# A change to a kernel

A Trainium2 kernel in raw Bass. Each change is traced through the code before it is run; then its result is given, and at the end why.

## The inputs

From the reference program:

~~~python
kernel_name = 'mk_decoder_postln_d2_seqx_r8_8a3c34'
~~~

The reference program's inputs, by name, type and shape:

~~~text
x: float32 [16, 128, 128]
ctx_2048: float32 [16, 128, 256]
mask_BxS2_fk1: float32 [16, 128]
L0_attn_norm_w: float32 [4, 128]
L0_attn_norm_b: float32 [4, 128]
L0_attn_in_proj_w: float32 [4, 512, 128]
L0_attn_conv_w: float32 [4, 256, 4]
L0_attn_conv_b: float32 [4, 256]
L0_attn_x_proj_w: float32 [4, 40, 256]
L0_attn_dt_proj_w: float32 [4, 256, 8]
L0_attn_dt_proj_b: float32 [4, 256]
L0_attn_A_log: float32 [4, 256, 16]
L0_attn_D: float32 [4, 256]
L0_attn_out_proj_w: float32 [4, 128, 256]
L0_attn_normf_w: float32 [128]
L0_attn_normf_b: float32 [128]
L0_xattn_W_src: float32 [256, 256]
L0_xattn_b_src: float32 [256]
L0_xattn_W_tgt: float32 [128, 128]
L0_xattn_b_tgt: float32 [128]
L0_xattn_W_out: float32 [128, 256]
L0_xattn_b_out: float32 [128]
L0_ffn_wqkv: float32 [2, 128, 1536]
L0_ffn_q_scale: float32 [2, 64]
L0_ffn_k_scale: float32 [2, 64]
L0_ffn_wo: float32 [2, 512, 128]
L0_ffn_ln_g: float32 [2, 128]
L0_ffn_ln_b: float32 [2, 128]
L0_ffn_w1: float32 [2, 128, 682]
L0_ffn_b1: float32 [2, 682]
L0_ffn_w2: float32 [2, 341, 128]
L0_ffn_b2: float32 [2, 128]
L1_attn_w_attn: float32 [384, 128]
L1_attn_b_attn: float32 [384]
L1_attn_w_proj: float32 [128, 128]
L1_attn_b_proj: float32 [128]
L1_xattn_Wq: float32 [128, 1024]
L1_xattn_Wkv: float32 [256, 2048]
L1_xattn_null_kv: float32 [2, 64]
L1_xattn_Wout: float32 [1024, 128]
L1_xattn_ln_scale: float32 [128]
L1_xattn_ln_bias: float32 [128]
L1_ffn_ln_g: float32 [128]
L1_ffn_ln_b: float32 [128]
L1_ffn_w1: float32 [512, 128]
L1_ffn_w2: float32 [128, 512]
~~~

## The kernel

This version passes the check below. Parts that the changes do not touch are left out, as marked.

~~~python
from contextlib import ExitStack
import numpy as np
import concourse.bass as bass
from concourse import mybir
ALU = mybir.AluOpType
ACT = mybir.ActivationFunctionType
F32 = mybir.dt.float32
BF16 = mybir.dt.bfloat16
U16 = mybir.dt.uint16
U32 = mybir.dt.uint32
AX = mybir.AxisListType
P = 128
NB = 16
T = 128
C = 128
BANK = 512
QB = 4
QT = QB * T
SEM_BASE = 140
NEG = -1e30
ML = 4
MD = 256
MC = MD // P
DS = 16
DR = 8
XPM = 2 * DS + DR
M_IN = 0
M_XP = M_IN + 2 * MD
M_DT = M_XP + MC * XPM
M_CB = M_DT + MD
M_DB = M_CB + MC
M_NW = M_DB + MC
M_NB = M_NW + 1
M_AL = M_NB + 1
M_WP = M_AL + MC * DS
M_D = M_WP
M_OUT = M_D + MC
M_W = M_OUT + MC * C
TINY = 2.0 ** -6
def quadratic():
    quad = 1.0 / 3 - 3.0 / 8 * TINY
    root = quad ** 0.5
# ... lines 43 to 48 left out
    def sb(self, name, shape, dt=F32):
        return self.ctx.enter_context(self.nc.sbuf_tensor(f"{self.tag}_{name}", shape, dt))
# ... lines 51 to 67 left out
def ln_stats(dve, chain, tiles, stats, mv, mv_ready):
    for j, t in enumerate(tiles):
        last = dve.bn_stats(stats[:, j, :], t)
    chain.link(last)
    for j in range(len(tiles)):
        last = dve.bn_aggr(mv[:, j, :], stats[:, j, :])
    last.then_inc(mv_ready, 1)
def ln_rstd(pool, n, mv, rstd, neghalf, eps, mv_ready, count, pool_step, pool_count, rstd_ready):
    pool.wait_ge(mv_ready, count)
    pool.tensor_scalar(rstd[:, 0:n], mv[:, 0:n, 1], eps, None, ALU.add).then_inc(pool_step, 1)
    pool.wait_ge(pool_step, pool_count)
    pool.tensor_tensor(rstd[:, 0:n], rstd[:, 0:n], neghalf[:, 0:n], ALU.pow).then_inc(rstd_ready, 1)
def ln_apply(dve, srcs, outs, mv, rstd):
    for j, (s, o) in enumerate(zip(srcs, outs)):
        last = dve.tensor_scalar(o, s, mv[:, j, 0:1], rstd[:, j:j + 1], ALU.subtract, ALU.mult)
    return last
class Weights:
    def __init__(self, nc, ctx, tag, w_dram, rows_dram=None):
        self.tag, self.w_dram, self.rows_dram = tag, w_dram, rows_dram
        self.W = ctx.enter_context(nc.sbuf_tensor(tag + "_W", [P, w_dram.shape[1]], F32))
# ... lines 88 to 90 left out
    def start(self, sp):
        sp.dma_start(self.W[:, :], self.w_dram).then_inc(self.loaded, 16)
# ... lines 93 to 113 left out
                dve.wait_ge(loaded, 64)
                dve.tensor_copy(k["identb"][:, :], k["ident"][:, :]).then_inc(cast, 1)
                dve.tensor_copy(k["masks"][:, :], stage[:, :]).then_inc(cast, 1)
                dve.tensor_copy(k["R"][:, :, :], k["X"][:, :, :]).then_inc(cast, 1)
        s.barrier()
def mamba_phase(nc, k, w_dram, taps_dram, next_weights):
    R, ident, neghalf = k["R"], k["ident"], k["neghalf"]
    NQ = NB // QB
# ... lines 122 to 128 stand in the diff
    H_SLOTS = 6
# ... lines 130 to 136 stand in the diff
        taps = s.sb("taps", [P, MC, 4, P])
        convw = s.sb("convw", [P, MC, 4, P])
        v = s.sb("v", [XPM, QT])
        ab = s.sb("ab", [P, MC, QT])
        rl = s.sb("rl", [P, MC, QT])
        se = s.sb("se", [P, MC, QT])
        small = s.sb("small", [P, MC, QT])
        center = s.sb("center", [P, QB])
        zs = s.sb("zs", [P, 3, MC, QT])
        u = s.sb("u", [P, 3, MC, QT])
        dt = s.sb("dt", [P, 2, MC, QT])
        dtu1 = s.sb("dtu1", [P, 2, QT])
        dBu1 = s.sb("dBu1", [P, 4, QT])
        rows = s.sb("rows", [P, SLOTS, 2, 2 * QT])
        A = s.sb("A", [P, 2, MC, DS])
        dA0 = s.sb("dA0", [P, 3, QT])
# ... lines 153 to 159 stand in the diff
        ps = s.banks()
# ... lines 161 to 167 stand in the diff
        term_of = lambda g: ps[:, D0_BANK, :] if g % MC == 0 else dBu1[:, g // MC % 4, :]
# ... lines 169 to 187 stand in the diff
            return RING * j + n + (j if n > OUT_AFTER else max(j - 1, 0))
        def ring_bank(n):
            return ps[:, RING_BANKS[(n - 1) % 2], :]
        def given(eng, n):
# ... lines 192 to 197 stand in the diff
                bank = ar.fill(pe)
                for b in range(QB):
                    ins = pe.transpose(bank[:, b * T:(b + 1) * T], xn[:, b, :], ident[:, :])
# ... lines 201 to 207 stand in the diff
                    held[0] = ar.fill(pe)
                ins = pe.matmul(held[0], convw[:, c, tap, :], hT[:, :, tap:tap + T], start=(tap == 0), stop=(tap == 3))
                if tap == 3:
                    ins.then_inc(q["a_done"], 1)
            elif w == "xp":
# ... lines 213 to 226 stand in the diff
                act.copy(zs[:, three, i, :], given(act, taken(j, 2 + i))).then_inc(q["a_used"], 1)
            elif w == "gate":
                act.wait_ge(q["a_used"], taken(j, 1 + MC))
# ... lines 230 to 245 stand in the diff
                act.activation(se[:, i, :], ab[:, i, :], ACT.Exp, scale=-1.0).then_inc(q["se_ready"], 1)
            elif w == "square":
                act.wait_ge(q["se_ready"], MC * j + i + 1)
                act.wait_ge(q["relu_ready"], MC * j + i + 1)
                act.activation(ring_bank(taken(j, 7 + i)), se[:, i, :], ACT.Square, scale=quadratic()[0], bias=k["vertex"][:, :]).then_inc(q["square_ready"], 1)
                act.activation(small[:, i, :], se[:, i, :], ACT.Relu, scale=-1.0, bias=k["tiny"][:, :]).then_inc(q["small_ready"], 1)
            elif w == "decay" and j % NQ == NQ - 1:
                decay(act, (j + 1) // NQ)
            elif w == "log":
                if j >= 1:
                    act.wait_ge(q["dA0_ready"], DS * j)
                    act.wait_ge(q["dA1_ready"], DS * j)
                act.activation(dt[:, to, i, :], se[:, i, :], ACT.Ln, bias=1.0).then_inc(q["log_ready"], 1)
            elif w == "apply":
                act.wait_ge(q["center_ready"], j + 1)
                for b in range(QB):
                    ins = act.activation(xn[:, b, :], R[:, quad * QB + b, :], ACT.Identity, bias=center[:, b:b + 1], scale=rstd[:, b:b + 1])
                ins.then_inc(q["xn_ready"], 1)
# ... lines 264 to 270 stand in the diff
            elif w == "dtu" and i == 1:
                pool.wait_ge(q["dt_ready"], MC * j + MC)
                pool.wait_ge(q["a_used"], taken(j, 1 + 2 * MC))
                pool.tensor_tensor(dtu1[:, to, :], dt[:, to, 1, :], u[:, three, 1, :], ALU.mult).then_inc(q["dtu1_ready"], 1)
        def ahead_vector(dve, ch, w, i, j, to, three, quad, first=False):
            tiles = [R[:, quad * QB + b, :] for b in range(QB)]
            if w == "stats":
                ln_stats(dve, ch, tiles, stats, mv, q["mv_ready"])
            elif w == "center":
                dve.wait_ge(q["rstd_ready"], j + 1)
                dve.wait_ge(q["mv_ready"], j + 1)
                for b in range(QB):
                    ins = dve.tensor_scalar(center[:, b:b + 1], mv[:, b, 0:1], rstd[:, b:b + 1], -1.0, ALU.mult, ALU.mult)
                ins.then_inc(q["center_ready"], 1)
            elif w == "series":
                dve.wait_ge(q["square_ready"], MC * j + i + 1)
                bank = ring_bank(taken(j, 7 + i))
                ch.link(dve.scalar_tensor_tensor(bank, bank, quadratic()[2], se[:, i, :], ALU.add, ALU.mult))
            elif w == "pick":
                dve.wait_ge(q["log_ready"], MC * j + i + 1)
                dve.wait_ge(q["small_ready"], MC * j + i + 1)
                dve.copy_predicated(dt[:, to, i, :], small[:, i, :].bitcast(U32), ring_bank(taken(j, 7 + i))).then_inc(q["a_used"], 1)
            elif w == "add":
                dve.wait_ge(q["a_used"], taken(j, 7 + i))
                dve.wait_ge(q["relu_ready"], MC * j + i + 1)
                dve.tensor_tensor(dt[:, to, i, :], dt[:, to, i, :], rl[:, i, :], ALU.add).then_inc(q["dt_ready"], 1)
            elif w == "dtu" and i == 0:
                dve.wait_ge(q["dt_ready"], MC * j + 1)
                dve.wait_ge(q["a_used"], taken(j, 1 + 2 * MC))
                if not first:
                    dve.wait_ge(q["dbu0_done"], DS * (j + 1))
                dve.tensor_tensor(ps[:, DTU0_BANK, :], dt[:, to, 0, :], u[:, three, 0, :], ALU.mult).then_inc(q["dtu0_ready"], 1)
        in_order = [w for turn in sorted(AHEAD) for w in AHEAD[turn]]
        def decay(act, layer):
# ... lines 305 to 315 stand in the diff
            src = rows_dram[half, :, :].rearrange("(k n) t -> k n t", k=2)[:, pair:pair + 2, :].rearrange("k n t -> k (n t)")
            sp.dma_start(rows[:, chunk % SLOTS, :, :], src.partition_broadcast(P)).then_inc(rows_in[chunk % SLOTS], 16)
        def rows_there(eng, g):
            chunk = g // STEPS
            if chunk >= 2:
                eng.wait_ge(rows_in[chunk % SLOTS], 16 * (chunk // SLOTS + (chunk % SLOTS >= 2)))
        def rows_free(sp, chunk):
            sp.wait_ge(q["dbu0_done"], DS // NC * (chunk - SLOTS + 1))
            sp.wait_ge(q["dbu1_done"], DS // NC * (chunk - SLOTS + 1))
            sp.wait_ge(q["hc_done"], STEPS * (chunk - SLOTS + 1))
        def stage_rows(sp, half):
            sp.dma_start(rows_dram[half, :, :], v[0:2 * DS, :]).then_inc(q["staged"], 16)
        def all_layers():
# ... lines 329 to 343 stand in the diff
            with nc.Block(no_gpsimd_drain=True) as block:
                @block.sync
                def _(sp):
                    def load_late(layer):
                        sp.dma_start(Ws[:, :], w_dram[bass.ds(layer, 1), :, M_WP:M_W].rearrange("l p w -> (l p) w")).then_inc(q["ws_loaded"], 16)
                    load_late(0)
# ... lines 350 to 357 stand in the diff
                            load_late(layer)
                        if quad == 1 and m == 0 and layer == ML - 1:
                            next_weights.start(sp)
                        if chunk >= SLOTS:
                            rows_free(sp, chunk)
                        load_rows(sp, chunk, f % 2)
                        if m == NC - 1 and f < ahead:
                            sp.wait_ge(q["a_used"], taken(f, 6))
# ... lines 366 to 368 left out
                    sp.wait_ge(q["ws_loaded"], 16 * ML)
                @block.vector
                def _(dve):
                    ch = Chain(dve, q["dve_step"])
                    def input_term(g):
                        f, i = divmod(g, NK)
# ... lines 375 to 385 left out
                            dve.wait_ge(q["hc_done"], g - H_SLOTS + 1)
                        dve.tensor_tensor_scan(h[:, g % H_SLOTS, :], decay_of(g), term_of(g), 0.0, ALU.mult, ALU.add).then_inc(q["scan_done"], 1)
                    def output(f, c):
                        if f % NQ == 0 and c == 0:
                            dve.wait_ge(q["ws_loaded"], 16 * (f // NQ + 1))
                        dve.wait_ge(q["acc_done"], NK * (f + 1) - MC + c + 1)
                        dve.scalar_tensor_tensor(ps[:, c, :], u[:, f % 3, c, :], Ws[:, M_D - M_WP + c:M_D - M_WP + c + 1], ps[:, c, :], ALU.mult, ALU.add).then_inc(q["skipped"], 1)
                    def gate(f, c):
# ... lines 394 to 417 stand in the diff
                    def input_term(g):
                        f, i = divmod(g, NK)
                        if i % STEPS == 1:
                            rows_there(pool, g)
                        if i == 1 and f >= 1:
                            pool.wait_ge(q["dtu1_ready"], f)
                        if g // MC >= 4:
# ... lines 425 to 428 left out
                    for g in range(END):
# ... lines 430 to 432 left out
                        if g >= 6:
                            pool.wait_ge(q["acc_done"], g - 5)
                        pool.tensor_tensor(hc[:, g % 6, :], h[:, g % H_SLOTS, :], row_of(g, 1), ALU.mult).then_inc(q["hc_done"], 1)
                        if g % MC == 0 and g + 5 < END:
                            input_term(g + 5)
                        for w, i, j in prepared(g):
                            if w != "convw" or j % NQ == NQ - 1:
                                ahead_pool(pool, w, i, j, (j + 1) % 2, (j + 1) % 3)
                @block.scalar
                def _(act):
                    def decays(g):
                        f, i = divmod(g, NK)
                        if f and i == 0 and f % NQ == 0:
                            act.wait_ge(q["A_ready"], f // NQ)
                        if i < MC and f >= 1:
                            act.wait_ge(q["dt_ready"], MC * (f - 1) + i + 1)
                        behind = 3 * MC if g % MC == 0 else 2 * MC
                        if g >= behind:
                            act.wait_ge(q["scan_done"], g - behind + 1)
                        act.activation(tokens(decay_of(g))[:, :, 1:T], tokens(dt[:, f % 2, g % MC, :])[:, :, 1:T],
# ... lines 453 to 463 stand in the diff
                        for w, i, j in prepared(g):
                            if w == "hT" and j % NQ == NQ - 1:
                                act.wait_ge(q["w_loaded"], 32 * ((j + 1) // NQ))
                            ahead_scalar(act, w, i, j, (j + 1) % 2, (j + 1) % 3, (j + 1) % NQ)
                @block.tensor
                def _(pe):
                    ar = Ring(ps, RING_BANKS, q["a_done"], q["a_used"])
                    def summed(g):
                        f, i = divmod(g, NK)
                        pe.wait_ge(q["hc_done"], g + 1)
                        if f >= 1 and i < MC:
                            pe.wait_ge(q["y_ready"], MC * (f - 1) + i + 1)
                        pe.matmul(ps[:, g % MC, :], ident[:, :], hc[:, g % 6, :], start=(i < MC), stop=(i >= NK - MC)).then_inc(q["acc_done"], 1)
                    def project(f):
                        if f % NQ == 0:
                            pe.wait_ge(q["ws_loaded"], 16 * (f // NQ + 1))
                        pe.wait_ge(q["y_ready"], MC * (f + 1))
                        bank = ar.fill(pe)
# ... lines 482 to 484 left out
                        ins.then_inc(q["a_done"], 1)
                    for g in range(END + PROJECT_AT + 1):
                        if g >= NK and g % NK == PROJECT_AT:
                            project(g // NK - 1)
                        if LAG <= g < END + LAG:
                            summed(g - LAG)
                        for w, i, j in prepared(g):
                            if w == "in" and j % NQ == NQ - 1 and i == 0:
                                pe.wait_ge(q["w_loaded"], 32 * ((j + 1) // NQ))
                            if w == "conv" and j % NQ == NQ - 1 and i == 0:
                                pe.wait_ge(q["convw_ready"], (j + 1) // NQ)
                            ahead_tensor(pe, ar, w, i, j, (j + 1) % 2, (j + 1) % 3)
            s.barrier()
        with nc.Block(no_gpsimd_drain=True) as block:
            @block.sync
            def _(sp):
                load_ahead(sp, 0)
                sp.wait_ge(q["w_loaded"], 32)
                sp.wait_ge(q["a_used"], taken(0, 6))
# ... lines 504 to 510 left out
            def _(dve):
                dve.memset(hT[:, :, 0:3], 0.0).then_inc(q["init"], 1)
                dve.memset(dA0[:, :, :].rearrange("p s (b t) -> p s b t", b=QB)[:, :, :, 0:1], 0.0).then_inc(q["init"], 1)
                for bank in DECAY1_BANKS:
                    dve.memset(tokens(ps[:, bank, :])[:, :, 0:1], 0.0).then_inc(q["init"], 1)
                dve.wait_ge(q["w_loaded"], 32)
# ... lines 517 to 525 left out
            def _(act):
                act.wait_ge(q["w_loaded"], 32)
                decay(act, 0)
# ... lines 529 to 531 left out
            def _(pe):
                ar = Ring(ps, RING_BANKS, q["a_done"], q["a_used"])
                pe.wait_ge(q["w_loaded"], 32)
                for w, i in in_order:
                    if w == "conv" and i == 0:
                        pe.wait_ge(q["convw_ready"], 1)
                    ahead_tensor(pe, ar, w, i, 0, 0, 0)
        s.barrier()
        all_layers()
class Ring:
    def __init__(self, ps, banks, done, used):
        self.ps, self.banks, self.done, self.used, self.n = ps, banks, done, used, 0
    def fill(self, pe):
        if self.n >= len(self.banks):
            pe.wait_ge(self.used, self.n - len(self.banks) + 1)
        self.n += 1
        return self.ps[:, self.banks[(self.n - 1) % len(self.banks)], :]
# ... lines 549 to 556 left out
ATT_SEMS = "scores_done scores_used probs_ready pt_done pt_used pv_done o_used".split()
# ... lines 558 to 560 left out
        bank = ps[:, score_banks[h % NS], :]
# ... lines 562 to 585 left out
        bank = ps[:, O_BANKS[slot], 0:QB * G * (dh + 1)].rearrange("p (b g d) -> p b g d", b=QB, g=G)
# ... lines 587 to 601 left out
def att_scalar(act, q, ps, a, H, scale, width, others=None):
    def to_sbuf(h):
# ... lines 604 to 606 left out
        act.copy(a["pT"][:, h % 2, :], ps[:, PT_BANKS[h % 2], :]).then_inc(q["pt_used"], 1)
    for h in range(H):
        act.wait_ge(q["scores_used"], h + 1)
        pr = a["prob"][:, h % NPR, :, 0:width]
        act.activation(pr, pr, ACT.Exp, scale=scale).then_inc(q["probs_ready"], 1)
# ... lines 612 to 616 left out
def att_vector(dve, chain, q, ps, a, H, dh, G, null=None, score_banks=(0, 1, 6), others=None):
    NS = len(score_banks)
    def finish(i):
# ... lines 620 to 623 left out
        if null is not None:
            dve.wait_ge(q["null_out"], i + 1)
            chain.link(dve.tensor_tensor(a["otmp"][:, :, :, :], o, null["part"][:, i % 2, :, :].unsqueeze(2), ALU.add))
# ... lines 627 to 629 left out
        dve.tensor_tensor(out, o[:, :, :, 0:dh], bc(a["rec"][:, :, 0:G].unsqueeze(3), [P, QB, G, dh]), ALU.mult).then_inc(q["o_used"], 1)
    done = 0
    for h in range(H):
# ... lines 633 to 638 left out
        if null is not None:
            dve.wait_ge(q["a_used"], null["at"](h))
# ... lines 641 to 643 left out
        if null is not None:
            if h >= NPR:
                dve.wait_ge(q["null_out"], h - NPR + 1)
            dve.tensor_tensor(a["prob"][:, h % NPR, :, T:T + 1], null["scores"][:, :, h:h + 1], mx.unsqueeze(2), ALU.subtract)
        dve.tensor_tensor(a["prob"][:, h % NPR, :, 0:T], s, bc(mx.unsqueeze(2), [P, QB, T]), ALU.subtract).then_inc(q["scores_used"], 1)
# ... lines 649 to 654 left out
def att_buffers(s, H, dh, G, width=T):
    return dict(
        qT=s.sb("qT", [P, H * dh // P, QT]), kz=s.sb("kz", [P, H, QT]), vo=s.sb("vo", [P, QB, H, dh + 1]),
        prob=s.sb("prob", [P, NPR, QB, width]), pT=s.sb("pT", [P, 2, QT]), mx=s.sb("mx", [P, 2, QB]),
        rec=s.sb("rec", [P, QB, G]), osb=s.sb("osb", [P, QB, H * dh]), oT=s.sb("oT", [P, H * dh // P, QT]),
    )
def attention_phase(nc, k, d, kind):
    X, ident, neghalf = k["X"], k["ident"], k["neghalf"]
    H, dh, G = dict(cross0=(8, 16, 4), causal=(16, 8, 8), cross1=(16, 64, 1))[kind]
    scale = float(dh) ** -0.5
# ... lines 665 to 672 left out
    with ExitStack() as ctx:
# ... lines 674 to 678 left out
        xT = s.sb("xT", [P, QT])
        kT = s.sb("kT", [P, QT])
        res = s.sb("res", [P, QB, C])
        stats = s.sb("stats", [P, QB, 6])
        mv = s.sb("mv", [P, QB, 2])
        rstd = s.sb("rstd", [P, QB])
        ctq = s.sb("ctq", [P, 2, QT]) if KC == 2 else None
# ... lines 686 to 710 left out
        if kind == "cross1":
            a_ring = lambda: Ring(ps, (6, 7), q["a_done"], q["a_used"])
            hs = BANK // dh
            def schedule(now, before):
# ... lines 715 to 734 left out
        def load_context(sp, quad):
            sp.dma_start(ctq[:, :, :], d["ctx"][:, :, bass.ds(quad * QT, QT)]).then_inc(q["ctx_loaded"], 16)
            if kind == "cross0":
                sp.dma_start(mrow[:, :], d["mask_r"][bass.ds(quad * QT, QT)].partition_broadcast(P)).then_inc(q["ctx_loaded"], 16)
        with nc.Block(no_gpsimd_drain=True) as block:
# ... lines 740 to 753 left out
            def _(dve):
                dve.memset(a["vo"][:, :, :, dh:dh + 1], 1.0).then_inc(q["init"], 1)
                if kind == "cross1":
# ... lines 757 to 761 left out
                    dve.tensor_tensor(by_head(qn[:, :]), by_head(wq), bc(nk[:, :].unsqueeze(1), [P, H, dh]), ALU.mult).then_inc(q["dve_step"], 1)
# ... lines 763 to 769 left out
        def run(quad, now, before, more=False):
            norms = (2 if kind == "cross1" else 1) if before else 0
            if kind == "cross1":
                order, work, at = schedule(now, before)
                null["at"] = lambda h: at[("n", 0)]
            with nc.Block(no_gpsimd_drain=True) as block:
                ahead = [] if before else d["ahead"]
                if KC == 2 and more or ahead:
                    @block.sync
                    def _(sp):
# ... lines 780 to 788 left out
                        else:
                            sp.wait_ge(q["a_used"], max(n for w, n in at.items() if w[0] in "kv"))
# ... lines 791 to 798 left out
                if kind == "cross1":
                    @block.tensor
                    def _(pe):
                        ar = a_ring()
                        def do(w):
                            c = w[1]
                            if w[0] == "n":
                                pe.wait_ge(q["a_used"], at[("x", 0)])
                            if w[0] == "o":
                                pe.wait_ge(q["o_used"], 2 * c + 2)
                            if w[0] == "y":
                                if ar.n:
                                    pe.wait_ge(q["a_used"], ar.n)
# ... lines 812 to 833 left out
                            ins.then_inc(q["a_done"], 1)
# ... lines 835 to 837 left out
                        def before_scores(h):
                            if h % 2 == 0:
                                pe.wait_ge(q["a_used"], at[("q", h // 2)])
                            if h == 0 and before:
                                pe.wait_ge(q["d_used"], 1)
                        def before_values(h):
                            if h % hs == 0:
                                pe.wait_ge(q["a_used"], at[("v", QB - 1, h // hs)])
# ... lines 846 to 850 left out
                    def _(act):
                        ar = a_ring()
# ... lines 853 to 876 left out
                else:
                    @block.tensor
                    def _(pe):
                        ar, dr = a_ring(), d_ring()
                        if before:
                            project_out(pe, dr.fill(pe)).then_inc(q["d_done"], 1)
# ... lines 883 to 888 left out
                        ins.then_inc(q["a_done"], 1)
# ... lines 890 to 898 left out
                        pe.matmul(kring.fill(pe), wq, xT[:, :], start=True, stop=True).then_inc(kring.done, 1)
# ... lines 900 to 904 left out
                        ar.drained(pe)
# ... lines 906 to 917 left out
                        ins.then_inc(q["a_done"], 1)
                    if now:
                        @block.scalar
                        def _(act):
                            ar = a_ring()
                            act.copy(xT[:, :], ar.take(act)).then_inc(q["a_used"], 1)
                            if kind == "causal":
                                act.activation(kT[:, :], ar.take(act), ACT.Identity, bias=bk).then_inc(q["a_used"], 1)
                                act.activation(a["qT"][:, 0, :], ar.take(act), ACT.Identity, bias=bq).then_inc(q["a_used"], 1)
                            att_scalar(act, q, ps, a, H, scale, width)
                            act.copy(a["oT"][:, 0, :], ar.take(act)).then_inc(q["a_used"], 1)
                @block.gpsimd
                def _(pool):
                    def norm(j):
                        ln_rstd(pool, QB, mv, rstd, neghalf, 1e-6 if j + 1 < norms else 1e-5, q["mv_ready"], j + 1, q["pool_step"], j + 1, q["rstd_ready"])
                    if kind == "cross1" and now:
                        for h in range(H):
# ... lines 935 to 937 left out
                            pool.tensor_tensor(null["part"][:, h % 2, :, :], bc(a["prob"][:, h % NPR, :, T:T + 1], [P, QB, dh + 1]),
                                               bc(nv[:, :].unsqueeze(1), [P, QB, dh + 1]), ALU.mult).then_inc(q["null_out"], 1)
# ... lines 940 to 945 left out
                def _(dve):
                    ch = Chain(dve, q["dve_step"])
                    dr = d_ring()
                    tiles = [res[:, b, :] for b in range(QB)]
                    last = quad * QB - QB if now else quad * QB
                    outs = [X[:, bass.ds(last + b, 1), :].rearrange("p b c -> p (b c)") for b in range(QB)] if before else None
                    if now:
                        dve.tensor_copy(xq[:, :, :], X[:, bass.ds(quad * QB, QB), :]).then_inc(q["xq_ready"], 1)
# ... lines 954 to 996 left out
                    if kind != "cross1":
                        def split(h):
                            dve.tensor_scalar(a["kz"][:, h, :], kT[:, :], head(h), None, ALU.mult).then_inc(q["kz_ready"], 1)
# ... lines 1000 to 1030 left out
def join_phase(nc, k, tag, normf_dram=None):
    X, R, neghalf = k["X"], k["R"], k["neghalf"]
    NQ = NB // QB
    own = normf_dram is not None
    first = NQ if own else 0
    with ExitStack() as ctx:
# ... lines 1037 to 1039 left out
        stats = s.sb("stats", [P, 2 * NB, 6])
        mv = s.sb("mv", [P, 2 * NB, 2])
        rstd = s.sb("rstd", [P, 2 * NB])
        q = {n: s.sem(n) for n in "loaded dve_step pool_step mv_ready rstd_ready normed weighed joined".split()}
        quad = lambda a, n: a[:, n * QB:(n + 1) * QB]
        tiles = lambda a, n: [a[:, n * QB + b, :] for b in range(QB)]
        order = ([("S", 0), ("S", 1), ("A", 0), ("S", 2), ("A", 1), ("S", 3), ("A", 2), ("J", 0), ("A", 3)] if own else [("J", 0)])
        order += [("J", 1), ("B", 0), ("J", 2), ("B", 1), ("J", 3), ("B", 2), ("B", 3)]
        with nc.Block(no_gpsimd_drain=True) as block:
# ... lines 1049 to 1054 left out
            def _(dve):
                ch = Chain(dve, q["dve_step"])
                def normed(n, at, srcs, outs):
                    dve.wait_ge(q["rstd_ready"], at + 1)
                    dve.wait_ge(q["mv_ready"], at + 1)
                    return ln_apply(dve, srcs, outs, quad(mv, at), quad(rstd, at))
                for w, n in order:
                    if w == "S":
                        ln_stats(dve, ch, tiles(R, n), quad(stats, n), quad(mv, n), q["mv_ready"])
                    elif w == "A":
                        normed(n, n, tiles(R, n), tiles(t, n)).then_inc(q["normed"], 1)
# ... lines 1066 to 1070 left out
                    else:
                        normed(n, first + n, tiles(t, n), tiles(X, n)).then_inc(q["joined"], 1)
            @block.gpsimd
            def _(pool):
# ... lines 1075 to 1077 left out
                for w, n in order:
# ... lines 1079 to 1081 left out
                    elif w == "A":
# ... lines 1083 to 1086 left out
                        pool.tensor_tensor(quad(t, n), quad(t, n), bc(nf[:, 0:1, :], [P, QB, C]), ALU.mult).then_inc(q["pool_step"], 1)
                        pool.wait_ge(q["pool_step"], step)
                        pool.tensor_tensor(quad(t, n), quad(t, n), bc(nf[:, 1:2, :], [P, QB, C]), ALU.add).then_inc(q["weighed"], 1)
        s.barrier()
FL, FH, FD, FHID, FHC = 2, 8, 64, 341, 3
# ... lines 1092 to 1097 left out
def local_phase(nc, k, w_dram, rows_dram, rot_dram):
# ... lines 1099 to 1101 left out
    with ExitStack() as ctx:
        s = Scope(nc, ctx, "f")
        W = s.sb("W", [P, F_W])
# ... lines 1105 to 1114 left out
        hT = s.sb("hT", [P, QT])
# ... lines 1116 to 1121 left out
        stats = s.sb("stats", [P, QB, 6])
        mv = s.sb("mv", [P, QB, 2])
        rstd = s.sb("rstd", [P, QB])
# ... lines 1125 to 1173 left out
        def run(quad, now, before):
# ... lines 1175 to 1179 left out
            with nc.Block(no_gpsimd_drain=True) as block:
                @block.tensor
                def _(pe):
                    ar, dr = a_ring(), d_ring()
                    def turn(tile_of):
# ... lines 1185 to 1187 left out
                        ins.then_inc(q["a_done"], 1)
                    for w, i in steps:
                        if w == "S1":
                            pe.wait_ge(q["xq_ready"], 1)
                            pe.matmul(dr.fill(pe)[:, 0:QB * C // 2], shift[:, :], xq[:, :, C // 2:], start=True, stop=True).then_inc(q["d_done"], 1)
# ... lines 1193 to 1197 left out
                        elif w == "P":
# ... lines 1199 to 1201 left out
                            pe.matmul(ar.fill(pe), xT[:, b * T:(b + 1) * T], wqkv[:, n, :], start=True, stop=True).then_inc(q["a_done"], 1)
# ... lines 1203 to 1241 left out
                def _(act):
                    ar = a_ring()
# ... lines 1244 to 1293 left out
                def _(dve):
# ... lines 1295 to 1307 left out
                    tiles = [hn[:, b, :] for b in range(QB)]
# ... lines 1309 to 1369 left out
QH = 512
QHC = QH // P
MAGIC = 12582912.0
def quantile_position(n):
    at = np.float32(1.0 - 0.005) * np.float32(n - 1)
# ... lines 1375 to 1377 left out
def abs_quantile(nc, k, s, tag, a, n, buf, small, ones, ps):
# ... lines 1379 to 1386 left out
    W = 256
    PIECE = min(NM, 2560)
# ... lines 1389 to 1396 left out
    with nc.Block(no_gpsimd_drain=True) as block:
# ... lines 1398 to 1425 left out
        def _(dve):
# ... lines 1427 to 1429 left out
            def total_of(values, scale):
                for c in range(pieces):
                    at = slice(c * PIECE, (c + 1) * PIECE)
# ... lines 1433 to 1494 left out
def quantised_mlp_phase(nc, k, weights, out):
    X, ident, neghalf = k["X"], k["ident"], k["neghalf"]
    N1, N2 = NB * T, QHC * NB * T
    with ExitStack() as ctx:
        s = Scope(nc, ctx, "q")
        W = weights.W
# ... lines 1501 to 1505 left out
        NQ = NB // QB
        xq = s.sb("xq", [P, NQ, QB, C])
        hT = s.sb("hT", [P, NQ, QT])
# ... lines 1509 to 1513 left out
        small.update(base=s.sb("base", [P, QHC]), lower=s.sb("lower", [P, QHC]), word=s.sb("word", [P, 2], U16),
                     mask=s.sb("mask", [P, 1], mybir.dt.uint32))
# ... lines 1516 to 1518 left out
        stats = s.sb("stats", [P, NB, 6])
        mv = s.sb("mv", [P, NB, 2])
        rstd = s.sb("rstd", [P, NB])
# ... lines 1522 to 1552 left out
        with nc.Block(no_gpsimd_drain=True) as block:
            @block.vector
            def _(dve):
                ch = Chain(dve, q["dve_step"])
                def apply(n):
# ... lines 1558 to 1578 left out
            def _(act):
                for n in range(NQ):
                    act.wait_ge(q["turned_done"], n + 1)
                    act.activation(hT[:, n, :], ps[:, n, :], ACT.Identity,
                                   bias=W[:, 2 * QH + 1:2 * QH + 2], scale=W[:, 2 * QH:2 * QH + 1]).then_inc(q["hT_ready"], 1)
# ... lines 1584 to 1610 left out
        with nc.Block(no_gpsimd_drain=True) as block:
            @block.vector
            def _(dve):
# ... lines 1614 to 1621 left out
                def normalised(n):
                    dve.wait_ge(q["rstd_ready"], n + 1)
                    dve.wait_ge(q["mv_ready"], n + 1)
                    tiles = [X[:, n * QB + b, :] for b in range(QB)]
# ... lines 1626 to 1659 left out
def program(nc, ins, out):
    with ExitStack() as ctx:
        sb = lambda n, shape, dt=F32: ctx.enter_context(nc.sbuf_tensor(n, shape, dt))
        k = dict(
            X=sb("X", [P, NB, C]), R=sb("R", [P, NB, C]), ident=sb("ident", [P, P]), shift=sb("shift", [P, P]),
# ... lines 1665 to 1683 left out
def layouts(i):
# ... lines 1685 to 1701 left out
    xp = i["L0_attn_x_proj_w"].transpose(0, 2, 1)
# ... lines 1703 to 1749 left out
    decay = ((hd + f(0.4 * FD)) / f(1.4 * FD))[None, :] ** power[:, None]
# ... lines 1751 to 1760 left out
    ins = {n: nc.dram_tensor(f"in_{n}", a.shape, mybir.dt.from_np(a.dtype), kind="ExternalInput").ap() for n, a in arrays.items()}
# ... lines 1762 to 1765 left out
~~~

## The check

Each version is built for the chip and then run in the instruction-level simulator with its race detector on. The run must end, and the outputs must be finite and agree with the reference within bounds. A version can fail by a data race, a semaphore race, a deadlock, NaN or inf, wrong values, a read of memory that it has not written, or a refusal by the build. The simulator fills memory that was never written with NaN and refuses most reads of bytes that still belong to an earlier tile.

## Change 1, to the kernel above

~~~diff
--- before.py
+++ after.py
@@ -122,7 +122,7 @@
     NK = MC * DS
     LAG = 3
     PROJECT_AT = LAG + 8
-    OUT_AT = LAG + 9
+    OUT_AT = LAG + 10
     SLOTS = 4
     STEPS = 2 * MC
     NC = DS // 2
@@ -130,7 +130,7 @@
     rows_dram = nc.dram_tensor("m_rows_dram", [2, 2 * DS, QT], F32)
     with ExitStack() as ctx:
         s = Scope(nc, ctx, "m")
-        Wp = s.sb("Wp", [P, M_WP])
+        Wp = s.sb("Wp", [P, 2, M_WP])
         Ws = s.sb("Ws", [P, M_W - M_WP])
         xn = s.sb("xn", [P, QB, C])
         hT = s.sb("hT", [P, QB, T + 3])
@@ -153,7 +153,6 @@
         h = s.sb("h", [P, H_SLOTS, QT])
         hc = s.sb("hc", [P, 6, QT])
         y = s.sb("y", [P, MC, QT])
-        o = s.sb("o", [P, QT])
         stats = s.sb("stats", [P, QB, 6])
         mv = s.sb("mv", [P, QB, 2])
         rstd = s.sb("rstd", [P, QB])
@@ -161,7 +160,7 @@
         names = ("w_loaded ws_loaded init dve_step exp_neg A_ready pool_step mv_ready rstd_ready xn_ready a_done a_used "
                  "convw_ready staged rows_in0 rows_in1 rows_in2 rows_in3 square_ready abs_ready relu_ready small_ready center_ready se_ready log_ready "
                  "dt_ready dtu0_ready dtu1_ready dbu0_done dbu1_done dA0_ready dA1_ready scan_done hc_done "
-                 "acc_done skipped y_ready out_used ").split()
+                 "acc_done skipped y_ready ").split()
         q = {n: s.sem(n) for n in names}
         DTU0_BANK, D0_BANK, DECAY1_BANKS = 2, 3, (6, 7)
         decay_of = lambda g: dA0[:, g // MC % 3, :] if g % MC == 0 else ps[:, DECAY1_BANKS[g // MC % 2], :]
@@ -169,19 +168,20 @@
         row_of = lambda g, which: rows[:, g // STEPS % SLOTS, which, (g // MC % 2) * QT:(g // MC % 2 + 1) * QT]
         rows_in = [q[f"rows_in{slot}"] for slot in range(SLOTS)]
         RING_BANKS = (4, 5)
-        cols = lambda a, n: Wp[:, a:a + n]
-        inw = cols(M_IN, 2 * MD)
-        xpw = cols(M_XP, MC * XPM).rearrange("p (k c) -> p k c", k=MC)
-        dtw = cols(M_DT, MD)
-        al = cols(M_AL, MC * DS).rearrange("p (k c) -> p k c", k=MC)
+        cols = lambda lay, a, n: Wp[:, lay, a:a + n]
+        inw = [cols(lay, M_IN, 2 * MD) for lay in range(2)]
+        xpw = [cols(lay, M_XP, MC * XPM).rearrange("p (k c) -> p k c", k=MC) for lay in range(2)]
+        dtw = [cols(lay, M_DT, MD) for lay in range(2)]
+        al = [cols(lay, M_AL, MC * DS).rearrange("p (k c) -> p k c", k=MC) for lay in range(2)]
         outw = Ws[:, M_OUT - M_WP:M_OUT - M_WP + MC * C].rearrange("p (k c) -> p k c", k=MC)
         tokens = lambda t: t.rearrange("p (b t) -> p b t", b=QB)
-        AHEAD = {-9: [("stats", 0), ("rstd", 0)], -5: [("center", 0)], -4: [("apply", 0)], -2: [("turn", 0)],
-                 0: [("convw", 0), ("hT", 0)], 2: [("in", 0), ("in", 1)], 3: [("zc", 0)], 4: [("zc", 1), ("conv", 0), ("conv", 1)],
-                 5: [("conv", 2), ("conv", 3)], 6: [("conv", 4), ("conv", 5)], 7: [("conv", 6), ("conv", 7)], 8: [("gate", 0)],
-                 12: [("xp", 0)], 13: [("proj", 0)], 14: [("decay", 0)], 15: [("dtp", 0)], 16: [("dtp", 1), ("soft", 0)],
-                 17: [("square", 0)], 18: [("soft", 1)], 19: [("square", 1)], 20: [("log", 0), ("series", 0)], 21: [("log", 1)],
-                 22: [("series", 1), ("pick", 0)], 23: [("add", 0)], 24: [("pick", 1)], 25: [("add", 1)], 26: [("dtu", 1)], 30: [("dtu", 0)]}
+        AHEAD = {-21: [("stats", 0), ("rstd", 0)], -16: [("center", 0)], -15: [("apply", 0)], -12: [("turn", 0)],
+                 -10: [("convw", 0), ("hT", 0)], -8: [("in", 0)], -6: [("in", 1)], -5: [("zc", 0)], -3: [("zc", 1), ("conv", 0)],
+                 -2: [("conv", 1)], -1: [("conv", 2)], 0: [("conv", 3)], 1: [("conv", 4)], 2: [("conv", 5)], 3: [("conv", 6)], 4: [("conv", 7)],
+                 7: [("gate", 0)], 11: [("decay", 0)], 12: [("xp", 0)], 15: [("proj", 0)], 16: [("dtp", 0), ("dtp", 1)], 18: [("soft", 0)],
+                 19: [("square", 0)], 20: [("soft", 1)], 21: [("square", 1)], 22: [("log", 0), ("series", 0)], 23: [("log", 1)],
+                 24: [("series", 1), ("pick", 0)], 25: [("add", 0), ("pick", 1)], 26: [("add", 1)], 27: [("dtu", 1)], 30: [("dtu", 0)]}
+        GATE = 7
         OUT_AFTER = 1 + 2 * MC
         RING = 8
         def taken(j, n):
@@ -192,6 +192,7 @@
             eng.wait_ge(q["a_done"], n)
             return ring_bank(n)
         held = [None]
+        layer_slot = lambda j: (j + 1) // NQ % 2
         def ahead_tensor(pe, ar, w, i, j, to, three):
             if w == "turn":
                 pe.wait_ge(q["xn_ready"], j + 1)
@@ -201,7 +202,7 @@
                 ins.then_inc(q["a_done"], 1)
             elif w == "in":
                 pe.wait_ge(q["a_used"], taken(j, 1))
-                pe.matmul(ar.fill(pe), inw[:, MD + i * P:MD + (i + 1) * P], hT[:, :, 3:], start=True, stop=True).then_inc(q["a_done"], 1)
+                pe.matmul(ar.fill(pe), inw[layer_slot(j)][:, MD + i * P:MD + (i + 1) * P], hT[:, :, 3:], start=True, stop=True).then_inc(q["a_done"], 1)
             elif w == "conv":
                 c, tap = divmod(i, 4)
                 if tap == 0:
@@ -213,14 +214,14 @@
                 pe.wait_ge(q["a_used"], taken(j, 1 + 2 * MC))
                 bank = ar.fill(pe)
                 for c in range(MC):
-                    ins = pe.matmul(bank[0:XPM], xpw[:, c, :], u[:, three, c, :], start=(c == 0), stop=(c == MC - 1))
+                    ins = pe.matmul(bank[0:XPM], xpw[layer_slot(j)][:, c, :], u[:, three, c, :], start=(c == 0), stop=(c == MC - 1))
                 ins.then_inc(q["a_done"], 1)
             elif w == "dtp":
                 pe.wait_ge(q["a_used"], taken(j, 6))
-                pe.matmul(ar.fill(pe), dtw[0:XPM, i * P:(i + 1) * P], v[:, :], start=True, stop=True).then_inc(q["a_done"], 1)
+                pe.matmul(ar.fill(pe), dtw[layer_slot(j)][0:XPM, i * P:(i + 1) * P], v[:, :], start=True, stop=True).then_inc(q["a_done"], 1)
         def ahead_scalar(act, w, i, j, to, three, quad):
             if w == "hT":
-                act.activation(hT[:, :, 3:], tokens(given(act, taken(j, 1))), ACT.Identity, bias=cols(M_NB, 1), scale=cols(M_NW, 1)).then_inc(q["a_used"], 1)
+                act.activation(hT[:, :, 3:], tokens(given(act, taken(j, 1))), ACT.Identity, bias=cols(layer_slot(j), M_NB, 1), scale=cols(layer_slot(j), M_NW, 1)).then_inc(q["a_used"], 1)
             elif w == "zc":
                 if j >= 2 and i == 0:
                     act.wait_ge(q["y_ready"], MC * (j - 1))
@@ -230,16 +231,17 @@
                 for c in range(MC):
                     act.activation(zs[:, three, c, :], zs[:, three, c, :], ACT.Silu)
                 for c in range(MC):
-                    act.activation(u[:, three, c, :], given(act, taken(j, 2 + MC + c)), ACT.Silu, bias=cols(M_CB + c, 1)).then_inc(q["a_used"], 1)
+                    act.activation(u[:, three, c, :], given(act, taken(j, 2 + MC + c)), ACT.Silu, bias=cols(layer_slot(j), M_CB + c, 1)).then_inc(q["a_used"], 1)
                 act.preload_act_table_set("natural_log_exp_and_others")
             elif w == "proj":
                 if j >= 1:
                     act.wait_ge(q["staged"], 16 * j)
+                act.wait_ge(q["a_used"], taken(j, 6) - 1)
                 act.copy(v[:, :], given(act, taken(j, 6))[0:XPM]).then_inc(q["a_used"], 1)
             elif w == "soft":
                 if j >= 1:
                     act.wait_ge(q["dt_ready"], MC * j)
-                bank, bias = given(act, taken(j, 7 + i)), cols(M_DB + i, 1)
+                bank, bias = given(act, taken(j, 7 + i)), cols(layer_slot(j), M_DB + i, 1)
                 act.activation(ab[:, i, :], bank, ACT.Abs, bias=bias).then_inc(q["abs_ready"], 1)
                 act.activation(rl[:, i, :], bank, ACT.Relu, bias=bias).then_inc(q["relu_ready"], 1)
                 act.wait_ge(q["abs_ready"], MC * j + i + 1)
@@ -264,7 +266,7 @@
         def ahead_pool(pool, w, i, j, to, three):
             if w == "convw":
                 pool.wait_ge(q["w_loaded"], 32 * max((j + 1) // NQ, 1))
-                by_tap = inw[:, 0:MD].rearrange("p (c e) -> p c e", c=MC).unsqueeze(2)
+                by_tap = inw[layer_slot(j)][:, 0:MD].rearrange("p (c e) -> p c e", c=MC).unsqueeze(2)
                 pool.tensor_tensor(convw[:, :, :, :], taps[:, :, :, :], bc(by_tap, [P, MC, 4, P]), ALU.mult).then_inc(q["convw_ready"], 1)
             elif w == "rstd":
                 ln_rstd(pool, QB, mv, rstd, neghalf, 1e-5, q["mv_ready"], j + 1, q["pool_step"], j + 1, q["rstd_ready"])
@@ -305,11 +307,11 @@
             if layer:
                 act.wait_ge(q["w_loaded"], 32 * layer)
             count = max(layer, 1)
-            act.activation(A[:, layer % 2, :, :], al, ACT.Exp).then_inc(q["exp_neg"], 1)
+            act.activation(A[:, layer % 2, :, :], al[layer % 2], ACT.Exp).then_inc(q["exp_neg"], 1)
             act.wait_ge(q["exp_neg"], count)
             act.mul(A[:, layer % 2, :, :], A[:, layer % 2, :, :], -1.0).then_inc(q["A_ready"], 1)
         def load_ahead(sp, layer):
-            sp.dma_start(Wp[:, :], w_dram[bass.ds(layer, 1), :, 0:M_WP].rearrange("l p w -> (l p) w")).then_inc(q["w_loaded"], 16)
+            sp.dma_start(Wp[:, layer % 2, :], w_dram[bass.ds(layer, 1), :, 0:M_WP].rearrange("l p w -> (l p) w")).then_inc(q["w_loaded"], 16)
             sp.dma_start(taps[:, :, :, :], taps_dram[bass.ds(layer, 1), :, :, :].rearrange("l c k e -> (l c) k e").partition_broadcast(P)).then_inc(q["w_loaded"], 16)
         def load_rows(sp, chunk, half):
             pair = 2 * (chunk % (DS // 2))
@@ -329,15 +331,12 @@
             QUADS = ML * NQ
             ahead = QUADS - 1
             END = QUADS * NK
-            def prepared(g):
-                items = []
+            schedule = {}
+            for j in range(ahead):
                 for turn in sorted(AHEAD):
-                    j, late = divmod(g - turn, NK)
-                    if late == 0 and 0 <= j < ahead and not (j == 0 and turn < 0):
-                        items += [(w, i, j) for w, i in AHEAD[turn]]
-                    if g == 0 and turn < 0:
-                        items += [(w, i, 0) for w, i in AHEAD[turn]]
-                return items
+                    at = turn if j or turn > GATE else (turn - min(AHEAD)) * (GATE + 2) // (GATE - min(AHEAD))
+                    schedule.setdefault(NK * j + at, []).extend((w, i, j) for w, i in AHEAD[turn])
+            prepared = lambda g: schedule.get(g, [])
             def projected(f):
                 j = f + 1
                 return taken(j, OUT_AFTER) + 1 if j < ahead else RING * ahead + j
@@ -350,8 +349,10 @@
                     for chunk in range(2, QUADS * NC):
                         f, m = divmod(chunk, NC)
                         layer, quad = divmod(f, NQ)
-                        if quad == NQ - 1 and m == 1 and layer < ML - 1:
-                            sp.wait_ge(q["a_used"], taken(f - 1, RING))
+                        if quad == 1 and m == 1 and layer < ML - 1:
+                            if layer:
+                                sp.wait_ge(q["a_used"], taken(layer * NQ - 2, RING))
+                                sp.wait_ge(q["convw_ready"], layer)
                             load_ahead(sp, layer + 1)
                         if quad == 0 and m == 7 and layer:
                             sp.wait_ge(q["a_used"], projected(f - 1))
@@ -394,24 +395,26 @@
                         dve.wait_ge(q["skipped"], MC * f + c + 1)
                         dve.tensor_tensor(y[:, c, :], ps[:, c, :], zs[:, f % 3, c, :], ALU.mult).then_inc(q["y_ready"], 1)
                     input_term(0)
-                    for g in range(END + OUT_AT + 3):
+                    for g in range(END + OUT_AT + 1):
                         f, i = g // NK - 1, g % NK
                         if f >= 0 and i == LAG + 1:
                             output(f, 0)
                             output(f, 1)
                             gate(f, 0)
                             gate(f, 1)
-                        if f >= 0 and i == OUT_AT + 2:
-                            dve.wait_ge(q["a_used"], projected(f))
+                        if f >= 0 and i == OUT_AT:
+                            dve.wait_ge(q["a_used"], projected(f) - 1)
+                            dve.wait_ge(q["a_done"], projected(f))
                             tiles = R[:, f % NQ * QB:(f % NQ + 1) * QB, :]
-                            dve.tensor_tensor(tiles, tiles, o[:, :].rearrange("p (b c) -> p b c", b=QB), ALU.add).then_inc(q["out_used"], 1)
+                            out = ring_bank(projected(f)).rearrange("p (b c) -> p b c", b=QB)
+                            dve.tensor_tensor(tiles, out, tiles, ALU.add).then_inc(q["a_used"], 1)
                         if g + 1 < END and (g + 1) % MC == 0:
                             input_term(g + 1)
                         if g < END:
                             scan(g)
                         for w, i, j in prepared(g):
                             if w == "stats" and j >= NQ - 1:
-                                dve.wait_ge(q["out_used"], j + 2 - NQ)
+                                dve.wait_ge(q["a_used"], projected(j + 1 - NQ))
                             ahead_vector(dve, ch, w, i, j, (j + 1) % 2, (j + 1) % 3, (j + 1) % NQ)
                 @block.gpsimd
                 def _(pool):
@@ -453,11 +456,7 @@
                                        ACT.Exp, scale=A[:, f // NQ % 2, g % MC, i // MC:i // MC + 1]).then_inc(q["dA0_ready" if g % MC == 0 else "dA1_ready"], 1)
                     for g in range(3):
                         decays(g)
-                    for g in range(END + OUT_AT + 1):
-                        if g >= NK and g % NK == OUT_AT:
-                            if g // NK >= 2:
-                                act.wait_ge(q["out_used"], g // NK - 1)
-                            act.copy(o[:, :], given(act, projected(g // NK - 1))).then_inc(q["a_used"], 1)
+                    for g in range(END):
                         ready = g + 4 if g % MC == 0 else g + 2
                         if ready < END:
                             decays(ready)
~~~

### Trace

1. Hunks in order.
- `OUT_AT` 12 to 13.
- `Wp` gains a two-layer dimension; SBUF growth M_WP floats.
- `o` and semaphore `out_used` go.
- `cols`, `inw`, `xpw`, `dtw`, `al` become indexed by layer slot.
- `AHEAD` is respread from -21 to 30; `GATE = 7`.
- `layer_slot(j) = (j+1)//NQ % 2` is used in in, xp, dtp, hT, gate, soft, convw.
- `proj` gains a wait on `a_used`.
- `decay` and `load_ahead` use `layer % 2`.
- `prepared` becomes a dictionary.
- The weight load moves to quad 1, m 1, with waits on `a_used` and `convw_ready`.
- Vector adds the out projection straight from PSUM into R and increments `a_used`.
- Scalar loses the copy into `o`.

2. Space. M_IN 512, XP 80, DT 256, CB 2, DB 2, NW 1, NB 1, AL 32: M_WP = 886. Growth is 886*4 = 3544 bytes, less `o` of 2048: 1496 bytes per partition. Growth is small and many buffers are left out, so no total is formed.

3. Ring numbering. Fills per j: turn 1, in 2 and 3, conv 4 and 5, xp 6, dtp 7 and 8; RING = 8. The out projection of quad f comes at PROJECT_AT = 11 of the next quad. `taken(j, n) = 8j + n + (j if n > 5 else max(j-1, 0))`. For j = 1: n=5 gives 13, n=6 gives 15, so slot 14 is a projection, and `projected(0)` = taken(1,5)+1 = 14. For j = 0: 1 to 8, no projection; taken(1,1) = 9. For j = 2: taken(2,1) = 18, taken(2,5) = 22, projected(1) = 23, taken(2,6) = 24. taken(1,8) = 17. Consistent: 17 then 18.

4. Does the new order of PE fills match? Item j at turn t sits at g = 32j + t. For j = 1 turn -12 is g 20, in at 24 and 26, conv 0 at 29 through conv 7 at 36, xp at 44, dtp at 48. Projection of f = 0 is at g = 32 + 11 = 43, before xp at 44. Conv 4 at g 33 is fill 13, projection 14, xp 15. But which of the previous j's fills lie near? j = 0's dtp is at g 16, before g 20. Good: fills 7, 8 then 9. The order agrees.

5. j = 0 remap: at = (turn+21)*9//28 for turn <= 7. Turn -21 gives 0; -16: 45//28 = 1; -15: 1; -12: 2; -10: 3; -8: 4; -6: 4; -5: 5; -3: 5; -2: 6; -1: 6; 0: 6; 1: 7; 2: 7; 3: 7; 4: 8; 7: 9. Order is monotone, and decay at 11 follows. Within equal `at` lists extend in turn order. Fill order on PE: turn, in0, in1, conv, xp, dtp. Good.

6. Does every engine consume in ring order, since `a_used` is a counter? The consumers are hT (1), zc (2, 3), gate (4, 5), proj (6), pick (7, 8) and now the vector add for projections. Fill n waits a_used >= n-1, so fill n needs n-2 used... `fill` with self.n = n-1 waits n-2+... : self.n - 2 + 1 = n-2. So slot n reuses bank of n-2, and needs a_used >= n-2. At most two entries are open. Two different engines could then count out of order. For projected(f) = 14, neighbours are 13 (gate, scalar) and 15 (proj, scalar). The vector add waits `projected(f) - 1` = 13 on `a_used`, so uses 1 to 13 precede. Proj now waits `taken(j,6) - 1` = 14, so the add precedes the copy. Both neighbours are ordered. For j = 0, proj waits 5, which gate raises on the same engine.

7. Pick on vector (7 and 8) versus scalar hT of the next j (9). hT for j = 1 is at g 22, pick 1 of j = 0 at g 25. Fill 9 (turn at g 20) needs a_used >= 7, which is pick 0 of j = 0, at g 24 on vector. The scalar's hT of 9 does not wait for 8 to be used: `given(act, taken(j, 1))` waits only a_done. Can scalar then increment a_used before pick 1? Pick 0 increments to 7 and fill 9 is released, done; hT could run before pick 1 does, raising a_used to 8 while bank of fill 8 is still unread. Then fill 10 ("in" 0) has a wait `a_used >= taken(j,1)` = 9, so it needs both. `in` at 10 uses bank of 8, needing >= 8, and the stricter 9 covers both.

8. Does the out-of-order case hurt other waits? `add` i=1 waits a_used >= taken(0,8) = 8, in order to see pick 1's write. With hT having made the 8th increment, the count 8 might come without pick 1; but pick 1 is earlier on the same vector queue. Same-engine read-after-write needs the semaphore by the Trainium skill's vector page, so a wait met by a different increment is the semaphore-race class. At j = 0: vector order: g 24 series 1, pick 0; g 25 add 0, pick 1; g 26 add 1. Add 0 waits 7; prior increments are 1 to 6 and pick 0; can hT supply the 7th? hT needs fill 9, which needs a_used >= 7, so no. Add 1 waits 8: candidates pick 1 and hT 9.

9. Is hT ordered after pick 1 by queue position and other waits? Scalar's order: hT of j = 1 at g 22, in the list after turn sorting. Schedule at key 22: j = 0's `log 0` (turn 22) appended first, then j = 1's turn -10. Log 1 is at g 23, after hT on scalar. Pick 1 waits `log_ready >= 2`, which is log 1, after hT on the scalar queue. Does this cycle? hT at g 22 waits a_done >= 9; fill 9 at g 20 on PE needs a_used >= 7, which is pick 0 (vector, g 24). Pick 0 waits log_ready >= 1 (log 0, before hT on scalar), small_ready (square 0), and series 0. But vector reaches pick 0 only after its own earlier items: series 1 at g 24, preceding pick 0 in the list. Series 1 waits square_ready >= 2, square 1 on scalar at g 21, before hT. Vector scans at g <= 24 need decays: scalar at g issues decays(g+4) or (g+2), so by g 21 decays up to 24 for even and 23 for odd were issued; scan(24) needs decays(24), issued at g 20. Input_term and hc follow from pool. PE is stalled at g 20 on fill 9.

10. What does the PE stall at g 20 block? Within g 20, `summed(17)` runs before the prepared items. The stalled PE cannot run summed(18) onward. Pool at g >= 6 waits `acc_done >= g-5`: hc(24) needs acc_done >= 19, that is summed(18), at PE g 21. So pool stalls at hc(24), having finished hc(23). Vector scan(g) waits `hc_done >= g - H_SLOTS + 1` = g - 5: scan(24) needs 19. Pool gives 24. Fine, so vector reaches g 24 end. Vector's input_term(24) is made at g 23; dBu0 rows exist. Pool's odd input terms are made at g even for g+5, so term 23 was made at g 18, and 25 at g 20. Vector's scan(24) is even. Pick 0 therefore runs, before any scan(25).

11. Vector at g 24 pick 0 needs scalar only up to log 0, at g 22 before hT. Scalar decays at g 22 precede: decays(26) waits scan_done >= 26-6+1 = 21; at g 21 decays(23) waits 23-4+1 = 20. All are met by vector. The square items at 21 need PE's dtp fills at g 16, with `soft` on a_done 8; dtp 1 fill 8 needs a_used >= 6, given. So no deadlock: pick 0 raises 7, fill 9 proceeds, hT consumes, and scalar reaches log 1 at g 23.

12. So on scalar hT (9) issues before log 1 (g 23), and pick 1 depends on log 1. hT's increment therefore always comes before pick 1's: a_used = 8 is made by hT, and pick 1 makes 9. Question: what of add 1's wait of 8? It is met by hT's increment while pick 1 may be in flight. `dve.wait_ge(q["a_used"], taken(j, 7 + i))` = 8 no longer covers the same-engine write of dt by pick 1. The add reads `dt[:, to, 1, :]` immediately after pick 1, with only scan(26) and input_term(26) between (input_term at g 25 precedes pick; scan(26) is between).

13. Does another wait close it? After pick 1 at g 25, vector g 26: scan(26), then add 1. Scan(26) waits hc_done >= 21, decay, and lines left out; none depends on pick 1. `relu_ready` is scalar's. The Trainium skill says the DRAIN makes no same-engine read safe, while one intervening instruction removed the measured staleness; that is an observation, and the detector goes by semaphores. The old order put turn of the next j at -2, g 30, after pick 1 at 24, so 8 was exact there.

14. Other waits on the same count: PE `in` waits 9, which needs both. Weight load for layer 1 at quad 1 goes to the unused slot 1; for layer 2, waits `taken(2,8)` and `convw_ready >= 1`, slot 0's readers. Decay at turn 11 precedes. R's add then `stats` for j >= 3 waits projected, with projection add at 32(f+1)+13. These close. Vector add reads one PSUM and one SBUF operand, legal.

15. Forecast: the build and slots hold, no cycle appears, and arithmetic stays right. The certain fault is the add 1 wait at count 8, supplied by hT instead of pick 1, leaving `dt` read without an ordered completion. A data race on `dt` is the expected report, with a semaphore race on `a_used` as the close alternative.

Verdict before the run: it fails with a data race (chance of passing: 16 in 100).

### Result

The version failed with a data race.

~~~text
RaceCondition: Single-core race (core 0)
READ(m_dt) without proper synchronization with prior op WRITE(m_dt) which is DVE instruction #98, but this READ is only synchronized with DVE instructions through #95.
Prior Instruction I-1014 : DVE CopyPredicated wait:S[m_small_ready]>=2 out=[dt.float32@m_dt_set+1536:[[2048, 128], [1, 512]]] in=[dt.uint32@m_small_set+512:[[1024, 128], [1, 512]], dt.float32@m_ps_set+2560:[[4096, 128], [1, 512]]]  update:S[m_a_used]++1
Current Instruction I-1021 : DVE TensorTensor wait:S[m_relu_ready]>=2 out=[dt.float32@m_dt_set+1536:[[2048, 128], [1, 512]]] in=[dt.float32@m_dt_set+1536:[[2048, 128], [1, 512]], dt.float32@m_rl_set+512:[[1024, 128], [1, 512]]] op=AluOpType.add  update:S[m_dt_ready]++1
~~~

## Trying a fix

Step 12 found it: I-1014 is `pick` 1, whose `m_a_used` increment arrives ninth because `hT` supplies the eighth; I-1021 is `add` 1, so its wait for 8 does not cover DVE #98. `hT` must follow both `log` 1 and `pick` 1.

~~~diff
--- before.py
+++ after.py
@@ -177,5 +177,5 @@
         tokens = lambda t: t.rearrange("p (b t) -> p b t", b=QB)
         AHEAD = {-21: [("stats", 0), ("rstd", 0)], -16: [("center", 0)], -15: [("apply", 0)], -12: [("turn", 0)],
-                 -10: [("convw", 0), ("hT", 0)], -8: [("in", 0)], -6: [("in", 1)], -5: [("zc", 0)], -3: [("zc", 1), ("conv", 0)],
+                 -10: [("convw", 0)], -8: [("hT", 0), ("in", 0)], -6: [("in", 1)], -5: [("zc", 0)], -3: [("zc", 1), ("conv", 0)],
                  -2: [("conv", 1)], -1: [("conv", 2)], 0: [("conv", 3)], 1: [("conv", 4)], 2: [("conv", 5)], 3: [("conv", 6)], 4: [("conv", 7)],
                  7: [("gate", 0)], 11: [("decay", 0)], 12: [("xp", 0)], 15: [("proj", 0)], 16: [("dtp", 0), ("dtp", 1)], 18: [("soft", 0)],
@@ -222,4 +222,6 @@
         def ahead_scalar(act, w, i, j, to, three, quad):
             if w == "hT":
+                if j >= 1:
+                    act.wait_ge(q["a_used"], taken(j, 1) - 1)
                 act.activation(hT[:, :, 3:], tokens(given(act, taken(j, 1))), ACT.Identity, bias=cols(layer_slot(j), M_NB, 1), scale=cols(layer_slot(j), M_NW, 1)).then_inc(q["a_used"], 1)
             elif w == "zc":
~~~

`hT` moves to g 24, after `log` 1 at 23, and waits for count 8, so only `pick` 1 can supply it. The new wait risks a cycle: `pick` 1 sits at vector g 25, but the decays, input terms and `hc_done` counts it needs were issued before scalar g 24 and tensor g 24. All printed increments of `a_used` then fall in ring order. Left-out lines and a fault hidden behind this one remain the risk. Chance of passing: 80 in 100.

The patched version passed the check.

The run confirms the cause and the patched order: no race or deadlock was reported, though the patched version was not run on a chip. The patch cures the fault, since count 8 now proves `pick` 1. It gives up two turns of `hT`'s lead, and `in` 0 at g 24 waits for it. The move and the wait were not tested apart. A separate semaphore for `pick` might serve `add` instead; that was not tried.

## Why change 1 failed

The deciding rule, from the message and the Trainium skill's VectorE page, is that a same-engine read after write needs a wait or an explicit drain.

In the passing kernel `hT` of j = 1 stood at g 32 on scalar, behind `decays(33)` at g 31, which waits `dt_ready` >= 2.

The page also measured that one intervening vector instruction removed staleness, and `scan(26)` intervenes, so harm on a chip is unsettled.

The trace in hindsight. Steps 9, 12 and 13 decided it and hold on the point that counts: the eighth `a_used` comes from `hT`.

Step 6's "Fill n waits a_used >= n-1" is false: it is n-2, as that step then derives. Step 12's "only scan(26) and input_term(26) between" is false: `input_term(26)` runs at g 25 before `pick` 1, so only `scan(26)` lies between. Step 13 rests the old kernel's safety on schedule positions; a wait that closes it is the `dt_ready` wait in `decays(33)`. Step 14 is false in counting `convw_ready >= 1` among the waits for slot 0's readers: that `convw` is j = 3's, where `layer_slot(3)` is 1, and the wait guards the single `taps` buffer that `load_ahead` overwrites.

Steps 10 and 13 pass over left-out lines. Reaching `add` 1 settles that nothing deadlocked before it. Step 8 is false in calling a wait met by a different increment the semaphore-race class: `pick` 1's uncounted increment is ordered after the counted one of `hT`, through `log` 1 on the scalar queue, which makes it safe for the wait. The semaphore race of step 15 was accordingly not reported; what remained was the unordered read of `dt`. The patched version's pass shows no second fault behind the first.

To carry over. When a software pipeline moves the next item's work earlier, recount every wait on a counter that several engines raise, and ask whether the moved increment can supply a count that used to prove another instruction's completion.
